# A change to a kernel

A Trainium2 kernel in Tile for eight cores. Each change is traced through the code before it is run; then its result is given, and at the end why.

## The inputs

From the reference program:

~~~python
kernel_name = 'mk_xattn_ffn_d1_seqx_r4_42dba7'
~~~

The reference program's inputs, by name, type and shape, before any split over the cores:

~~~text
x: bfloat16 [4, 512, 512]
ctx_2048: bfloat16 [4, 512, 512]
L0_xattn_q_w: bfloat16 [512, 2048]
L0_xattn_q_b: bfloat16 [2048]
L0_xattn_k_w: bfloat16 [512, 2048]
L0_xattn_k_b: bfloat16 [2048]
L0_xattn_v_w: bfloat16 [512, 2048]
L0_xattn_v_b: bfloat16 [2048]
L0_xattn_ki_w: bfloat16 [512, 2048]
L0_xattn_ki_b: bfloat16 [2048]
L0_xattn_vi_w: bfloat16 [512, 2048]
L0_xattn_vi_b: bfloat16 [2048]
L0_xattn_o_w: bfloat16 [2048, 512]
L0_xattn_o_b: bfloat16 [512]
L0_xattn_nq_s: bfloat16 [2048]
L0_xattn_nkt_s: bfloat16 [2048]
L0_xattn_nki_s: bfloat16 [2048]
L0_ffn_w1: bfloat16 [1408, 512]
L0_ffn_w2: bfloat16 [512, 1408]
L0_ffn_w3: bfloat16 [1408, 512]
~~~

## The kernel

This version passes the check below.

~~~python
import math
from contextlib import ExitStack
import concourse.bass as bass
import concourse.tile as tile
from concourse import mybir
from concourse.libnrt import (
    PhysicalAddress,
    get_dma_mask_from_physical,
    logical_to_physical_core_id,
)
BF = mybir.dt.bfloat16
F32 = mybir.dt.float32
ALU = mybir.AluOpType
ACT = mybir.ActivationFunctionType
AX = mybir.AxisListType
ET = mybir.EngineType
P = 128
NH = 8
MAGIC = 12582912.0
SAFE = 76.0
GROUP = [list(range(8))]
def input_shard_spec():
    pair = ("core_a", "core_b")
    every = ("core_a", "core_b", "hbm")
    spec = {
        "x": (pair, None, None),
        "ctx_2048": (pair, None, None),
        "L0_xattn_o_w": ("hbm", None),
        "L0_ffn_w1": (every, None),
        "L0_ffn_w3": (every, None),
        "L0_ffn_w2": (every, None),
    }
    for n in ("q", "k", "v", "ki", "vi"):
        spec[f"L0_xattn_{n}_w"] = (None, "hbm")
        spec[f"L0_xattn_{n}_b"] = ("hbm",)
    for n in ("nq_s", "nkt_s", "nki_s"):
        spec[f"L0_xattn_{n}"] = ("hbm",)
    return spec
def _target(arm, rank):
    base = arm.logical - arm.logical % 8
    phys = logical_to_physical_core_id(base + rank, arm.node_id_4)
    pa = PhysicalAddress.from_phys(phys, node_id=arm.node_id_4)
    return pa, get_dma_mask_from_physical(int(arm) % 128, phys)
def kernel(tc, ins, outs):
    nc = tc.nc
    with ExitStack() as es:
        _body(tc, nc, ins, outs[0], es)
def _body(tc, nc, ins, out, es):
    x = ins["x"]
    ctx = ins["ctx_2048"]
    W = {n: ins[f"L0_xattn_{n}_w"] for n in ("q", "k", "v", "ki", "vi", "o")}
    w1, w2, w3 = ins["L0_ffn_w1"], ins["L0_ffn_w2"], ins["L0_ffn_w3"]
    hh = nc.sync.partition_id() & 1
    cp = es.enter_context(tc.sbuf_pool(name="const", bufs=1))
    wp = es.enter_context(tc.sbuf_pool(name="work", bufs=2))
    absr = cp.tile([1, 8, 4], F32, name="absr")
    wall = cp.tile([P, 8, 2112], BF, name="wall")
    ssr = cp.tile([P, 8], F32, name="ssr")
    colr = cp.tile([P, 4], F32, name="colr")
    por = [cp.tile([P, 512], F32, name=f"por{i}") for i in range(2)]
    fin = [cp.tile([P, 7, 256], BF, name=f"fin{i}") for i in range(4)]
    es.enter_context(tc.manual_schedule(engines={ET.PE, ET.Activation, ET.DVE, ET.Pool}))
    ones = cp.tile([P, P], BF, name="ones")
    nc.vector.memset(ones[:], 1.0)
    zeros = cp.tile([P, 64], BF, name="zeros")
    nc.vector.memset(zeros[:], 0.0)
    ident = cp.tile([P, P], BF, name="ident")
    nc.gpsimd.memset(ident[:], 0.0)
    nc.gpsimd.affine_select(
        out=ident[:], in_=ident[:], compare_op=ALU.not_equal, fill=1.0,
        base=0, pattern=[[-1, P]], channel_multiplier=1)
    onesf = cp.tile([P, P], F32, name="onesf")
    nc.vector.memset(onesf[:], 1.0)
    epsb = cp.tile([P, 5], F32, name="epsb")
    nc.vector.memset(epsb[:, 0:1], 1e-5)
    nc.vector.memset(epsb[:, 1:2], 2048 * 1e-6)
    nc.vector.memset(epsb[:, 2:3], math.log(2048.0 / math.sqrt(128.0)))
    nc.vector.memset(epsb[:, 3:4], -MAGIC)
    nc.vector.memset(epsb[:, 4:5], MAGIC)
    mhalf = cp.tile([P, 1], F32, name="mhalf")
    nc.vector.memset(mhalf[:], -0.5)
    ind = cp.tile([P, 4, 2], BF, name="ind")
    nc.vector.memset(ind[:, 0:2, 0:1], 1.0)
    nc.vector.memset(ind[:, 0:2, 1:2], 0.0)
    nc.vector.memset(ind[:, 2:4, 0:1], 0.0)
    nc.vector.memset(ind[:, 2:4, 1:2], 1.0)
    nc.vector.memset(ind[0:1, 2, 0:1], 1.0)
    nc.vector.memset(ind[0:1, 2, 1:2], 0.0)
    for f in fin[:3]:
        nc.vector.memset(f[:], 0.0)
    nc.scalar.preload_act_table_set("natural_log_exp_and_others")
    vec = cp.tile([64, P], BF, name="vec")
    for i, n in ((2, "ki_b"), (5, "nq_s"), (7, "nki_s"), (1, "k_b"), (6, "nkt_s"),
                 (0, "q_b"), (3, "v_b"), (4, "vi_b")):
        (nc.scalar if i in (2, 5, 7, 1) else nc.gpsimd).dma_start(
            out=vec[8 * i:8 * i + 8, :],
            in_=ins[f"L0_xattn_{n}"].rearrange("(h p) -> h p", p=P))
    cx = cp.tile([P, 4, 512], BF, name="cx", tag="cx")
    for i in range(2):
        nc.sync.dma_start(
            out=cx[:, 2 * i:2 * i + 2, :],
            in_=ctx[0, i * 256:(i + 1) * 256].rearrange("(t p) d -> p t d", p=P))
    wt = {}
    def loadw(n, a, b):
        if n not in wt:
            wt[n] = cp.tile([P, 4, 1024], BF, name=f"w{n}", tag=f"w{n}")
        nc.sync.dma_start(out=wt[n][:, :, a:b], in_=W[n].rearrange("(c p) n -> p c n", p=P)[:, :, a:b])
    xs = cp.tile([P, 4, 512], BF, name="xs")
    def loadx(i, off):
        nc.sync.dma_start(
            out=xs[:].rearrange("p (t s) d -> p s t d", s=2)[:, i],
            in_=x[0, bass.ds(off, 256), :].rearrange("(t p) d -> p t d", p=P))
    for a, b in ((0, 256), (256, 512)):
        loadw("ki", a, b)
        loadw("k", a, b)
    loadx(0, hh * 256)
    loadw("ki", 512, 768)
    loadw("k", 512, 768)
    loadx(1, 256 - hh * 256)
    loadw("ki", 768, 1024)
    loadw("k", 768, 1024)
    loadw("q", 0, 512)
    loadw("q", 512, 1024)
    n1 = cp.tile([P, 2, 512], BF, name="n1")
    n3 = cp.tile([P, 2, 512], BF, name="n3")
    n2 = cp.tile([64, 1408], BF, name="n2")
    nc.sync.dma_start(out=n1[:, 0, :], in_=w1[0:128, :])
    nc.sync.dma_start(out=n1[0:48, 1, :], in_=w1[128:176, :])
    nc.sync.dma_start(out=n3[:, 0, :], in_=w3[0:128, :])
    nc.sync.dma_start(out=n3[0:48, 1, :], in_=w3[128:176, :])
    nc.sync.dma_start(out=n2[:], in_=w2[:, :])
    for n in ("vi", "v"):
        loadw(n, 0, 512)
        loadw(n, 512, 1024)
    ow = cp.tile([P, NH, 512], BF, name="ow")
    nc.sync.dma_start(out=ow[:], in_=W["o"].rearrange("(h p) n -> p h n", p=P))
    ob = cp.tile([P, 512], BF, name="ob")
    nc.sync.dma_start(out=ob[:], in_=ins["L0_xattn_o_b"][:].partition_broadcast(P))
    kT = cp.tile([P, NH, 512], BF, name="kT", tag="kT")
    qT = cp.tile([P, NH, 512], BF, name="qT")
    aTA = cp.tile([P, NH, 256], BF, name="aTA")
    sso = cp.tile([P, 8], F32, name="sso")
    cT = cp.tile([P, 4, 512], BF, name="cT", tag="cT")
    xT = cp.tile([P, 4, 512], BF, name="xT", tag="xT")
    vA = cp.tile([P, 3, NH, 129], BF, name="vA")
    vM = cp.tile([P, NH, 258], BF, name="vM")
    mean = cp.tile([P, 4], F32, name="mean")
    mean127 = cp.tile([P, 4], F32, name="mean127")
    wr = cp.tile([P, 2112], BF, name="wr")
    wm = cp.tile([P, 2112], BF, name="wm")
    xb = cp.tile([P, 2, 512], F32, name="xb", tag="xn")
    nc.gpsimd.memset(fin[3][:], 0.0)
    nc.gpsimd.memset(vA[:, :, :, 128:129], 1.0)
    nc.gpsimd.memset(vM[:, :, 0:129], 0.0)
    nc.gpsimd.memset(vM[0:1, :, 128:129], 1.0)
    nc.gpsimd.memset(vM[:, :, 257:258], 1.0)
    nc.gpsimd.memset(vM[0:1, :, 257:258], 0.0)
    cc = es.enter_context(tc.collective(
        replica_groups=GROUP,
        shared_outs=[absr[:], wall[:], ssr[:], colr[:]] + [b[:] for b in por + fin],
        sems=10,
    ))
    s_abs, s_w, s_ss, s_col, s_p0, s_p1, *s_fin = cc.sems
    s_po = (s_p0, s_p1)
    def to_pair(buf_out, buf_in, sem):
        for arm in tc.SwitchCoreId([ET.Pool], n=128):
            pa, mask = _target(arm, (arm.logical % 8) ^ 1)
            cc.remote_dma(
                buf_out, buf_in, remote_sem=sem, pid=pa.pnc,
                routing_id=pa.rid, dma_engine_mask=mask,
            )
    def from_pair(buf_out, sem):
        cc.wait_inc(sem, 16, acquire=[buf_out])
    def to_rank0(i, buf_in):
        for arm in tc.SwitchCoreId([ET.Pool], n=128):
            me = arm.logical % 8
            if me:
                pa, mask = _target(arm, 0)
                cc.remote_dma(fin[i][:, me - 1, :], buf_in, remote_sem=s_fin[i], pid=pa.pnc,
                              routing_id=pa.rid, dma_engine_mask=mask)
            else:
                total = sum(
                    bin(get_dma_mask_from_physical(
                        logical_to_physical_core_id(arm.logical + r, arm.node_id_4),
                        int(arm) % 128)).count("1")
                    for r in range(1, 8))
                cc.wait_inc(s_fin[i], total, acquire=[fin[i][:]])
    def stats(src, dst):
        st = wp.tile([P, 6], F32, name="bst")
        nc.vector.bn_stats(st[:], src)
        nc.vector.bn_aggr(dst, st[:])
    with tc.psum_pool(name="ps1", bufs=1, reuse_waits="tile") as pp:
        def bank(name="mm"):
            return pp.tile([P, 512], F32, name=name, tag="mm", bufs=5)
        def tbank(shape, name):
            return pp.tile(shape, BF, name=name, tag="tp", bufs=2)
        def transpose_tokens(src, dst, t, pt, evac=None):
            for c in range(4):
                nc.tensor.transpose(pt[:, c, :], src[:, t, c * P:(c + 1) * P], ident[:])
            evac = evac or (nc.vector.tensor_copy if t % 2 else nc.scalar.copy)
            evac(dst[:, :, t * P:(t + 1) * P], pt[:])
        warm = pp.tile([P, P], F32, name="warm", tag="ss", bufs=1)
        def keep_warm(n):
            for i in range(n):
                nc.tensor.matmul(warm[:], ones[:], ones[:], start=True, stop=True)
        keep_warm(26)
        for t in range(4):
            transpose_tokens(cx, cT, t, pp.tile([P, 4, P], BF, name="ptc", tag="mm", bufs=5))
        keep_warm(6)
        pv = tbank([P, 64], "pv")
        nc.tensor.transpose(pv[:], vec[:], ident[0:64, 0:64])
        vecT = cp.tile([P, 8, 8], F32, name="vecT")
        nc.vector.tensor_copy(vecT[:].rearrange("p a b -> p (a b)"), pv[:])
        QB, KB, KIB = vecT[:, 0], vecT[:, 1], vecT[:, 2]
        vb = cp.tile([P, 8], F32, name="vb")
        bnd = cp.tile([P, 3], BF, name="bnd")
        sk = cp.tile([P, 3, 8], F32, name="sk")
        nc.vector.tensor_mul(sk[:, 0], vecT[:, 5], vecT[:, 7])
        nc.vector.tensor_mul(sk[:, 1], vecT[:, 5], vecT[:, 6])
        nc.vector.tensor_mul(sk[:, 2], sk[:, 1], vecT[:, 1])
        nc.vector.tensor_add(vb[:], vecT[:, 3], vecT[:, 4])
        nc.vector.tensor_reduce(bnd[:, 0:1], sk[:, 0:2].rearrange("p a b -> p (a b)"), AX.X, ALU.max,
                                apply_absolute_value=True)
        xn = cp.tile([P, 4, 512], BF, name="xn", tag="xn")
        mv1 = cp.tile([P, 4, 2], F32, name="mv1")
        rs1 = cp.tile([P, 4], F32, name="rs1")
        sqs = {}
        pss = pp.tile([P, 8, NH], F32, name="pss", tag="ss", bufs=1)
        nc.tensor.matmul(pss[:].rearrange("p t h -> p (t h)"), ones[:], zeros[:], start=True, stop=False, skip_group_check=True)
        def proj_k(h):
            ps = bank()
            hs = slice(h * P, (h + 1) * P)
            for c in range(4):
                nc.tensor.matmul(ps[:, 0:257], wt["ki"][:, c, hs], cT[:, c, 0:257],
                                 start=c == 0, stop=c == 3)
            for c in range(4):
                nc.tensor.matmul(ps[:, 257:512], wt["k"][:, c, hs], cT[:, c, 257:512],
                                 start=c == 0, stop=c == 3)
            kps[h] = ps
        kps = {}
        def square_k(h):
            ps = kps[h]
            sq = wp.tile([P, 512], BF, name="sq", bufs=5)
            nc.scalar.activation(sq[:, 0:257], ps[:, 0:257], ACT.Square, bias=KIB[:, h:h + 1])
            nc.scalar.activation(sq[:, 257:512], ps[:, 257:512], ACT.Square, bias=KB[:, h:h + 1])
            if h < 4:
                nc.scalar.activation(kT[:, h, 257:512], ps[:, 257:512], ACT.Identity,
                                     bias=sk[:, 2, h:h + 1], scale=sk[:, 1, h:h + 1])
            sqs[h] = sq
        def scale_k(h):
            ps = kps[h]
            nc.vector.tensor_scalar(kT[:, h, 0:257], ps[:, 0:257], KIB[:, h:h + 1],
                                    sk[:, 0, h:h + 1], ALU.add, ALU.mult)
            if h >= 4:
                nc.vector.tensor_scalar(kT[:, h, 257:512], ps[:, 257:512], KB[:, h:h + 1],
                                        sk[:, 1, h:h + 1], ALU.add, ALU.mult)
        def proj_q(h):
            ps = bank()
            hs = slice(h * P, (h + 1) * P)
            for c in range(4):
                nc.tensor.matmul(ps[:], wt["q"][:, c, hs], xT[:, c, :], start=c == 0, stop=c == 3)
            sq = wp.tile([P, 512], BF, name="sq", bufs=5)
            nc.scalar.activation(sq[:], ps[:], ACT.Square, bias=QB[:, h:h + 1])
            nc.vector.tensor_scalar(qT[:, h, :], ps[:], QB[:, h:h + 1], None, ALU.add)
            sqs[h] = sq
        def sumsq(h, o):
            for t in range(4):
                nc.tensor.matmul(pss[:, o + t, h:h + 1], sqs[h][:, t * P:(t + 1) * P], ones[:, 0:1],
                                 start=False, stop=h == NH - 1, skip_group_check=True)
        cen = cp.tile([P, 4, 512], BF, name="cen", tag="cx")
        cmb = cp.tile([P, 4, 3], BF, name="cmb")
        def token_means():
            pm = bank("pm")
            for c in range(4):
                for t in range(4):
                    nc.tensor.matmul(pm[:, 2 * c:2 * c + 2], cx[:, t, c * P:(c + 1) * P], ind[:, t, :],
                                     start=t == 0, stop=t == 3)
            pmv = pm[:, 0:8].rearrange("p (c k) -> p c k", k=2)
            nc.vector.tensor_scalar(cmb[:, :, 0], pmv[:, :, 0], 1.0 / 257, None, ALU.mult)
            nc.vector.tensor_scalar(cmb[:, :, 2], pmv[:, :, 1], 1.0 / 255, None, ALU.mult)
        def centre(c):
            for j, (a, b) in enumerate(((0, 257), (257, 512))):
                nc.vector.tensor_scalar(cen[:, c, a:b], cT[:, c, a:b], cmb[:, c, 2 * j:2 * j + 1],
                                        None, ALU.subtract)
        def weight_transpose(k):
            if k < 2:
                src = (n1, n3)[k]
                pt = tbank([P, 4, 176], "ptw")
                for c in range(4):
                    nc.tensor.transpose(pt[:, c, 0:128], src[:, 0, c * P:(c + 1) * P], ident[:])
                for c in range(4):
                    nc.tensor.transpose(pt[:, c, 128:176], src[0:48, 1, c * P:(c + 1) * P], ident[0:48, 0:48])
            else:
                pt = tbank([P, 11, 64], "ptw2")
                for j in range(11):
                    nc.tensor.transpose(pt[:, j, :], n2[:, j * P:(j + 1) * P], ident[0:64, 0:64])
            nc.scalar.activation(wm[:, k * 704:(k + 1) * 704], pt[:].rearrange("p c f -> p (c f)"),
                                 ACT.Abs, accum_out=ab[:, k:k + 1])
            nc.vector.tensor_copy(wr[:, k * 704:(k + 1) * 704], pt[:].rearrange("p c f -> p (c f)"))
        ab = cp.tile([P, 4], F32, name="ab")
        abo = cp.tile([1, 4], F32, name="abo")
        nc.vector.memset(ab[:], 0.0)
        LAG = 3
        def turn_x(t, evac):
            transpose_tokens(xn, xT, t, tbank([P, 4, P], "pt"), evac)
        def x_stats(t):
            for i in (t, t + 2):
                stats(xs[:, i, :], mv1[:, i, :])
        def normalise():
            nc.scalar.activation(rs1[:], mv1[:, :, 1], ACT.Ln, bias=epsb[:, 0:1])
            nc.scalar.activation(rs1[:], rs1[:], ACT.Exp, scale=-0.5)
            for t, eng in ((0, nc.vector), (1, nc.vector), (2, nc.vector), (3, nc.vector)):
                eng.tensor_scalar(
                    xn[:, t, :], xs[:, t, :], mv1[:, t, 0:1], rs1[:, t:t + 1], ALU.subtract, ALU.mult)
        for h in range(NH):
            proj_k(h)
            if h >= LAG:
                sumsq(h - LAG, 0)
            if h == 0:
                x_stats(0)
            if h < 5:
                square_k(h)
            if h == 3:
                normalise()
            if h < 4:
                scale_k(h)
            if h == 1:
                x_stats(1)
            if h == 6:
                turn_x(0, nc.scalar.copy)
                turn_x(1, nc.vector.tensor_copy)
                square_k(5)
                scale_k(4)
        turn_x(2, nc.scalar.copy)
        turn_x(3, nc.vector.tensor_copy)
        token_means()
        scale_k(5)
        for h in (6, 7):
            square_k(h)
            scale_k(h)
        thr = cp.tile([P, 4], F32, name="thr")
        nthr = cp.tile([P, 4], F32, name="nthr")
        def share_mean():
            pab = bank("pab")
            nc.tensor.matmul(pab[:, 0:4], onesf[:], ab[:], start=True, stop=True)
            nc.vector.tensor_copy(abo[:], pab[0:1, 0:4])
            inc = cc.remote_dma_broadcast_einops(absr[:], abo[:], remote_sem=s_abs, repeat="R p f -> S p R f")
            cc.wait_inc(s_abs, inc, acquire=[absr[:]])
        def thresholds():
            pam = bank("pam")
            nc.tensor.matmul(pam[:, 0:32], onesf[0:1, :], absr[:].rearrange("p r f -> p (r f)"),
                             start=True, stop=True)
            nc.vector.tensor_reduce(mean[:], pam[:, 0:32].rearrange("p (r f) -> p f r", f=4), AX.X, ALU.add)
            nc.vector.tensor_scalar(mean[:], mean[:], 1.0 / (1408 * 512), 1e-5, ALU.mult, ALU.max)
            nc.vector.tensor_scalar(thr[:], mean[:], 0.5 * (1 + 2.0 ** -20), None, ALU.mult)
            nc.vector.tensor_scalar(nthr[:], mean[:], -0.5 * (1 + 2.0 ** -20), None, ALU.mult)
            nc.vector.tensor_scalar(mean127[:], mean[:], 0.5 / 127.0, None, ALU.mult)
        def ternary(k):
            ks = slice(k * 704, (k + 1) * 704)
            nc.scalar.activation(wm[:, ks], wr[:, ks], ACT.Sign, bias=nthr[:, k:k + 1])
            nc.scalar.activation(wr[:, ks], wr[:, ks], ACT.Sign, bias=thr[:, k:k + 1])
            nc.gpsimd.tensor_tensor(wm[:, ks], wm[:, ks], wr[:, ks], ALU.add)
        for h in range(NH):
            proj_q(h)
            if h == 0:
                for k in range(NH - LAG, NH):
                    sumsq(k, 0)
            if h >= LAG:
                sumsq(h - LAG, 4)
            if h in (1, 2, 3):
                weight_transpose(h - 1)
            if h == 4:
                share_mean()
            if 1 <= h < 5:
                centre(h - 1)
            if h == 5:
                nc.vector.tensor_copy(cmb[:, :, 1:2], cen[:, :, 256:257])
                nc.vector.memset(cen[:, :, 256:257], 0.0)
        def scale_qk(eng, h):
            eng.tensor_tensor(kT[:, h, :], kT[:, h, :], rb[:, 0, :], ALU.mult)
            eng.tensor_tensor(qT[:, h, :], qT[:, h, :], rb[:, 1, :], ALU.mult)
        pc = bank("pc")
        def const_values(n, a, b):
            o = 0 if n == "vi" else 16
            w = b - a
            for h in range(NH):
                hs = slice(h * P, (h + 1) * P)
                for c in range(4):
                    nc.tensor.matmul(pc[:, o + w * h:o + w * h + w], wt[n][:, c, hs], cmb[:, c, a:b],
                                     start=c == 0, stop=c == 3)
        def proj_v(t, bank, between=None):
            n = "vi" if t < 2 else "v"
            dst = (vA[:, 0, :, 0:128], vA[:, 1, :, 0:128], vM[:, :, 129:257], vA[:, 2, :, 0:128])[t]
            for hf in range(2):
                ps = bank()
                for c in range(4):
                    nc.tensor.matmul(ps[:], cen[:, c, t * P:(t + 1) * P],
                                     wt[n][:, c, hf * 512:(hf + 1) * 512], start=c == 0, stop=c == 3)
                src = ps[:].rearrange("p (b d) -> p b d", d=P)
                (nc.scalar.copy if hf else nc.vector.tensor_copy)(dst[:, hf * 4:hf * 4 + 4], src)
                if between and not hf:
                    between()
        sumsq(NH - 3, 4)
        sumsq(NH - 2, 4)
        const_values("vi", 0, 2)
        sumsq(NH - 1, 4)
        own_ss = cp.tile([P, 8], F32, name="own_ss")
        hmax = cp.tile([P, 8], F32, name="hmax")
        nc.vector.tensor_reduce(own_ss[:], pss[:], AX.X, ALU.add)
        nc.vector.tensor_copy(sso[:, 0:4], own_ss[:, 0:4])
        nc.vector.tensor_copy(sso[:, 4:8:2], own_ss[:, 5:8:2])
        nc.vector.tensor_copy(sso[:, 5:8:2], own_ss[:, 4:8:2])
        to_pair(ssr[:], sso[:], s_ss)
        nc.vector.tensor_reduce(hmax[:], pss[:], AX.X, ALU.max)
        from_pair(ssr[:], s_ss)
        pcv = pc[:, 0:16].rearrange("p (h k) -> p h k", k=2)
        cv = cp.tile([P, 8], F32, name="cv")
        v256 = cp.tile([P, 8], BF, name="v256")
        nc.vector.tensor_copy(v256[:], pcv[:, :, 1])
        thresholds()
        rt = cp.tile([P, 8], F32, name="rt")
        rtb = cp.tile([P, 8], BF, name="rtb")
        rb = cp.tile([P, 2, 512], BF, name="rb")
        def rms():
            nc.vector.tensor_add(rt[:], ssr[:], own_ss[:])
            nc.scalar.activation(rt[:], rt[:], ACT.Ln, bias=epsb[:, 1:2])
            nc.scalar.activation(rtb[:], rt[:], ACT.Exp, scale=-0.5)
            for t in range(2):
                nc.gpsimd.tensor_tensor(xb[:, t, :], xs[:, 2 * t, :], ob[:], ALU.add)
            nc.gpsimd.tensor_tensor(hmax[:], hmax[:], rtb[:], ALU.mult)
            nc.gpsimd.tensor_tensor(hmax[:], hmax[:], rtb[:], ALU.mult)
        proj_v(0, bank, rms)
        p8s = []
        for i in range(2):
            p8 = bank("p8")
            for h in range(4):
                nc.tensor.matmul(p8[0:1, h * P:(h + 1) * P], v256[:, 4 * i + h:4 * i + h + 1], ident[:],
                                 start=True, stop=True)
            p8s.append(p8)
        for i in range(2):
            pb = bank("pb")
            for t in range(4):
                nc.tensor.matmul(pb[:, t * P:(t + 1) * P], rtb[:, 4 * i + t:4 * i + t + 1].to_broadcast([P, P]),
                                 ident[:], start=True, stop=True)
            (nc.vector.tensor_copy if i else nc.scalar.copy)(rb[:, i, :], pb[:])
        ternary(0)
        for i in range(2):
            nc.scalar.copy(vM[0:1, 4 * i:4 * i + 4, 0:128],
                           p8s[i][0:1, :].rearrange("p (h d) -> p h d", d=P))
        const_values("v", 2, 3)
        ternary(1)
        nc.vector.tensor_add(cv[:], vb[:], pcv[:, :, 0])
        nc.vector.tensor_add(cv[:], cv[:], pc[:, 16:24])
        chl = cp.tile([P, 8, 2], BF, name="chl")
        nc.vector.tensor_copy(chl[:, :, 0], cv[:])
        nc.vector.tensor_sub(chl[:, :, 1], cv[:], chl[:, :, 0])
    escale = 2048.0 / math.sqrt(128.0)
    aTB = cp.tile([P, NH, 512], BF, name="aTB", tag="wvi")
    rec = cp.tile([P, NH, 4, 2], F32, name="rec")
    x2 = cp.tile([P, 2, 512], F32, name="x2", tag="cx")
    poo = cp.tile([P, 2, 512], F32, name="poo", tag="wki")
    xcs = cp.tile([P, 2, 512], F32, name="xcs", tag="xT")
    xqs = cp.tile([P, 2, 2, 512], BF, name="xqs", tag="cT")
    am = cp.tile([P, 2], F32, name="am")
    st4 = cp.tile([P, 2, 4], F32, name="st4")
    sqj = cp.tile([P, 512], BF, name="sqj")
    mx = cp.tile([P, 2], F32, name="mx")
    qsc = cp.tile([P, 2], F32, name="qsc")
    sc = cp.tile([P, 2, 2], F32, name="sc")
    def flip(pt, u, evac=nc.scalar.copy):
        h, half = u % NH, u // NH
        for qc in range(2):
            nc.tensor.transpose(pt[:, qc, :], ohs[u][:, qc, :], ident[:])
        dst = aTB[:, h, bass.ds(guard[0], 256)] if half else aTA[:, h, :]
        evac(dst, pt[:, 0:2].rearrange("p t q -> p (t q)"))
    def const_row(ps):
        for j in range(4):
            for k in range(2):
                nc.tensor.matmul(ps[:, j * P:(j + 1) * P], hl[:, k, j:j + 1].to_broadcast([P, P]),
                                 ident[:], start=j + k == 0, stop=False, skip_group_check=True)
    def oproj(ps, s, heads=range(NH), const=False):
        aT = (aTA, aTB)[s // 2]
        if const:
            const_row(ps)
        for h in heads:
            nc.tensor.matmul(ps, aT[:, h, (s % 2) * P:(s % 2 + 1) * P], ow[:, h, :],
                             start=h == 0 and s % 2 == 1, stop=h == NH - 1, skip_group_check=True)
    def send_partial(t, ps):
        nc.scalar.copy(poo[:, t, :], ps)
        to_pair(por[t][:], poo[:, t, :], s_po[t])
        from_pair(por[t][:], s_po[t])
    def chain0():
        xt, xc = x2[:, 0, :], xcs[:, 0, :]
        mv, rs = st4[:, 0, 0:2], st4[:, 0, 3:4]
        a, q = am[:, 0:1], qsc[:, 0:1]
        stats(xt, mv)
        yield
        nc.gpsimd.tensor_scalar(rs, mv[:, 1:2], 1e-5, None, ALU.add)
        nc.gpsimd.tensor_tensor(rs, rs, mhalf[:], ALU.pow)
        yield
        nc.scalar.activation(xc, xt, ACT.Identity, bias=mv[:, 0:1], scale=-1.0)
        yield
        nc.vector.tensor_reduce(mx[:, 0:1], xc, AX.X, ALU.max, apply_absolute_value=True)
        yield
        nc.vector.tensor_scalar(a, mx[:, 0:1], rs, 1e-5, ALU.mult, ALU.max)
        nc.vector.reciprocal(q, a)
        nc.vector.tensor_scalar(q, q, rs, -127.0, ALU.mult, ALU.mult)
        yield
        nc.vector.tensor_scalar(xc, xc, q, MAGIC, ALU.mult, ALU.add)
        nc.vector.tensor_scalar(xqs[:, 0, 0, :], xc, MAGIC, None, ALU.subtract)
        nc.vector.tensor_scalar(sc[:, 0, :], mean127[:, 0:2], a, None, ALU.mult)
        yield
    def chain(t):
        xt, xc = x2[:, t, :], xcs[:, t, :]
        sm, nm, ssx, rs = (st4[:, t, i:i + 1] for i in range(4))
        a, q = am[:, t:t + 1], qsc[:, t:t + 1]
        nc.vector.scalar_tensor_tensor(xt, xt, 0.0, por[t][:], ALU.add, ALU.add, accum_out=sm)
        yield
        nc.vector.tensor_scalar(nm, sm, -1.0 / 512, None, ALU.mult)
        nc.vector.tensor_scalar(xc, xt, nm, None, ALU.add)
        nc.scalar.activation(sqj[:], xt, ACT.Square, bias=nm, accum_out=ssx)
        nc.vector.tensor_reduce(mx[:, t:t + 1], xc, AX.X, ALU.max, apply_absolute_value=True)
        nc.gpsimd.tensor_scalar(rs, ssx, 1.0 / 512, 1e-5, ALU.mult, ALU.add)
        nc.gpsimd.tensor_tensor(rs, rs, mhalf[:], ALU.pow)
        yield
        nc.vector.tensor_scalar(a, mx[:, t:t + 1], rs, 1e-5, ALU.mult, ALU.max)
        nc.vector.reciprocal(q, a)
        nc.vector.tensor_scalar(q, q, rs, 127.0, ALU.mult, ALU.mult)
        nc.vector.tensor_scalar(xc, xc, q, MAGIC, ALU.mult, ALU.add)
        nc.vector.tensor_scalar(xqs[:, 0, t, :], xc, MAGIC, None, ALU.subtract)
        nc.vector.tensor_scalar(sc[:, t, :], mean127[:, 0:2], a, None, ALU.mult)
        yield
    xqTs = {}
    def transpose_in(t, pt):
        for c in range(4):
            nc.tensor.transpose(pt[:, c, :], xqs[:, 0, t, c * P:(c + 1) * P], ident[:])
        xqT = xqs[:, 1, t, :].rearrange("p (c q) -> p c q", q=P)
        nc.scalar.copy(xqT, pt[:])
        xqTs[t] = xqT
    hl = cp.tile([P, 2, 4], BF, name="hl")
    PTs, ohs, tmps, late, guard = {}, {}, {}, [], []
    def finish_values():
        if late:
            u, qc, avv, r = late.pop()
            nc.vector.tensor_tensor(tmps[u][:, qc], avv[:, :, 0:128],
                                    r.rearrange("p (a o) -> p a o", o=1).to_broadcast([P, 2, P]), ALU.mult)
            if qc:
                (nc.vector if u == NU - 1 else nc.gpsimd).tensor_tensor(
                    ohs[u][:], tmps[u][:, :, 0], tmps[u][:, :, 1], ALU.add)
    NU = 2 * NH
    with tc.psum_pool(name="ps2", bufs=1, reuse_waits="tile") as pp:
        def scores(u):
            h, half = u % NH, u // NH
            PTs[u] = wp.tile([P, 4, 256], BF, name="PT", bufs=3)
            s2 = pp.tile([P, 4, 256], F32, name="s2", tag="s", bufs=2)
            for kc in range(4):
                nc.tensor.matmul(s2[:, kc, :], kT[:, h, kc * P:(kc + 1) * P],
                                 qT[:, h, half * 256:half * 256 + 256], start=True, stop=True)
            nc.scalar.activation(PTs[u][:], s2[:], ACT.Exp, scale=escale)
        def values(u, qc):
            h, half = u % NH, u // NH
            if qc == 0:
                ohs[u] = wp.tile([P, 2, P], BF, name="oh", bufs=4)
                tmps[u] = wp.tile([P, 2, 2, P], F32, name="tmp", bufs=2)
            PT = PTs[u]
            qs = slice(qc * P, (qc + 1) * P)
            av = pp.tile([P, 512], F32, name="av", tag="av", bufs=3)
            mm = lambda o, k, v, **kw: nc.tensor.matmul(o, PT[:, k, qs], v, skip_group_check=True, **kw)
            mm(av[:, 0:258], 2, vM[:, h, :], start=True, stop=False)
            mm(av[:, 0:129], 0, vA[:, 0, h, :], start=False, stop=False)
            mm(av[:, 0:129], 1, vA[:, 1, h, :], start=False, stop=False)
            mm(av[:, 129:258], 3, vA[:, 2, h, :], start=False, stop=True)
            avv = av[:, 0:258].rearrange("p (a b) -> p a b", a=2)
            r = rec[:, h, 2 * half + qc, :]
            nc.vector.reciprocal(r, avv[:, :, 128])
            finish_values()
            late.append((u, qc, avv, r))
        def small(name):
            return pp.tile([P, 512], F32, name=name, tag="av", bufs=3)
        col = cp.tile([P, 4], F32, name="col")
        def const_col():
            pr = small("pr")
            for j in range(4):
                for h in range(NH):
                    nc.tensor.matmul(pr[:, 2 * j:2 * j + 2], ow[:, h, j * P:(j + 1) * P], chl[:, h, :],
                                     start=h == 0, stop=h == NH - 1)
            prs = cp.tile([P, 8], F32, name="prs")
            nc.vector.tensor_copy(prs[:], pr[:, 0:8])
            prv = prs[:].rearrange("p (j k) -> p j k", k=2)
            nc.vector.tensor_add(col[:], prv[:, :, 0], prv[:, :, 1])
            to_pair(colr[:], col[:], s_col)
        def const_split():
            nc.vector.tensor_add(col[:], col[:], colr[:])
            nc.vector.tensor_copy(hl[:, 0, :], col[:])
            nc.vector.tensor_sub(hl[:, 1, :], col[:], hl[:, 0, :])
        bm = cp.tile([1, 4], F32, name="bm")
        spare = cp.tile([1, 1], mybir.dt.int32, name="spare")
        def bound_rows():
            pb = small("pbnd")
            for i in range(3):
                nc.tensor.matmul(pb[0:1, i * P:(i + 1) * P], bnd[:, i:i + 1], ident[:], start=True, stop=True)
            nc.vector.tensor_reduce(bm[:, 0:3], pb[0:1, 0:3 * P].rearrange("p (a b) -> p a b", a=3),
                                    AX.X, ALU.max)
            nc.gpsimd.tensor_tensor(bm[:, 3:4], bm[:, 0:1], bm[:, 0:1], ALU.mult)
            nc.gpsimd.tensor_tensor(bm[:, 3:4], bm[:, 3:4], bm[:, 1:2], ALU.mult)
            nc.gpsimd.tensor_tensor(bm[:, 3:4], bm[:, 3:4], bm[:, 2:3], ALU.mult)
            nc.gpsimd.tensor_scalar(bm[:, 3:4], bm[:, 3:4], (SAFE / escale) ** 2, -256.0, ALU.is_lt, ALU.mult)
            nc.gpsimd.tensor_scalar(spare[:], bm[:, 3:4], 256.0, None, ALU.add)
        def guarded():
            qm = cp.tile([P, 2], F32, name="qm")
            qr = cp.tile([P, 2], F32, name="qr")
            qp = cp.tile([P, 512], BF, name="qp", tag="n1")
            qt = cp.tile([P, 4, P], BF, name="qt", tag="n3")
            qo = cp.tile([P, P], F32, name="qo")
            qb = cp.tile([P, P], BF, name="qb")
            def head(h):
                for qc in range(4):
                    q0 = qc * P
                    s1 = pp.tile([P, 512], F32, name="s1", tag="av", bufs=3)
                    nc.tensor.matmul(s1[:], qT[:, h, q0:q0 + P], kT[:, h, :], start=True, stop=True)
                    for i, (a, b) in enumerate(((0, 257), (257, 512))):
                        nc.vector.tensor_reduce(qm[:, i:i + 1], s1[:, a:b], AX.X, ALU.max)
                    nc.vector.tensor_scalar(qm[:], qm[:], -escale, None, ALU.mult)
                    for i, (a, b) in enumerate(((0, 257), (257, 512))):
                        nc.scalar.activation(qp[:, a:b], s1[:, a:b], ACT.Exp, scale=escale, bias=qm[:, i:i + 1])
                    pt = pp.tile([P, 4, P], BF, name="ptg", tag="tp", bufs=1)
                    for kc in range(4):
                        nc.tensor.transpose(pt[:, kc, :], qp[:, kc * P:(kc + 1) * P], ident[:])
                    nc.scalar.copy(qt[:], pt[:])
                    av = pp.tile([P, 512], F32, name="avg", tag="av", bufs=3)
                    mm = lambda o, k, v, **kw: nc.tensor.matmul(o, qt[:, k, :], v, skip_group_check=True, **kw)
                    mm(av[:, 0:258], 2, vM[:, h, :], start=True, stop=False)
                    mm(av[:, 0:129], 0, vA[:, 0, h, :], start=False, stop=False)
                    mm(av[:, 0:129], 1, vA[:, 1, h, :], start=False, stop=False)
                    mm(av[:, 129:258], 3, vA[:, 2, h, :], start=False, stop=True)
                    avv = av[:, 0:258].rearrange("p (a b) -> p a b", a=2)
                    nc.vector.reciprocal(qr[:], avv[:, :, 128])
                    nc.vector.tensor_scalar(qo[:], avv[:, 0, 0:128], qr[:, 0:1], None, ALU.mult)
                    nc.vector.scalar_tensor_tensor(qb[:], avv[:, 1, 0:128], qr[:, 1:2], qo[:], ALU.mult, ALU.add)
                    pf = pp.tile([P, 4, P], BF, name="ptf", tag="tp", bufs=1)
                    nc.tensor.transpose(pf[:, 0, :], qb[:], ident[:])
                    aT = (aTA, aTB)[qc // 2]
                    nc.scalar.copy(aT[:, h, (qc % 2) * P:(qc % 2 + 1) * P], pf[:, 0, :])
            with tc.If(guard[0] != 0):
                with tc.For_i(0, NH, 1) as i:
                    head(i)
        def vbank():
            return small("pv")
        scale_qk(nc.vector, 0)
        proj_v(1, vbank)
        scale_qk(nc.vector, 1)
        scores(0)
        const_col()
        nc.vector.tensor_reduce(bnd[:, 1:3], hmax[:].rearrange("p (a b) -> p a b", a=2), AX.X, ALU.max)
        scale_qk(nc.vector, 2)
        scale_qk(nc.vector, 3)
        ternary(2)
        proj_v(2, vbank)
        inc_w = cc.remote_dma_broadcast_einops(wall[:], wm[:], remote_sem=s_w, repeat="R p f -> S p R f")
        from_pair(colr[:], s_col)
        bound_rows()
        scores(1)
        scale_qk(nc.vector, 4)
        scale_qk(nc.vector, 5)
        scores(2)
        proj_v(3, vbank)
        for h in (6, 7):
            scale_qk(nc.vector, h)
        ch0 = chain0()
        for u in range(NU):
            if u == NH + 2:
                finish_values()
                guarded()
            if 2 <= u and u + 1 < NU:
                scores(u + 1)
            if u + 1 == NU:
                pC = pp.tile([P, 4, 256], F32, name="pC", tag="s", bufs=2)[:, 0:2].rearrange("p a b -> p (a b)")
                oproj(pC, 3, range(5))
            values(u, 0)
            if u > 1:
                pt = pp.tile([P, 2, P], BF, name="pt", tag="tp", bufs=1)
                flip(pt, u - 2, nc.vector.tensor_copy if u < NH and u % 2 == 0 else nc.scalar.copy)
            if u + 2 == NU:
                nc.scalar.preload_act_table_set("silu_and_others")
            values(u, 1)
            if u == 5:
                const_split()
            if u == 7:
                guard.append(nc.values_load(
                    spare[:], min_val=0, max_val=256,
                    skip_runtime_bounds_check_because="a comparison gives 0 or 1, so this is 0 or 256"))
            if u == 8:
                cc.wait_inc(s_w, inc_w, acquire=[wall[:]])
            if u == NH + 2:
                pA = small("pA")
                oproj(pA[:], 1)
                nc.scalar.copy(poo[:, 0, :], pA[:])
                to_pair(por[0][:], poo[:, 0, :], s_po[0])
            if u == NH + 3:
                from_pair(por[0][:], s_po[0])
                nc.gpsimd.tensor_tensor(xb[:, 0, :], xb[:, 0, :], por[0][:], ALU.add)
                pB = small("pB")
                oproj(pB[:], 0, const=True)
                nc.vector.tensor_add(x2[:, 0, :], xb[:, 0, :], pB[:])
            if u in (11, 12, 13):
                next(ch0)
            if u >= 14:
                finish_values()
            if u == 14:
                next(ch0)
                next(ch0)
        next(ch0)
        def last_flip(u, tag):
            flip(pp.tile([P, 4, P], BF, name="pt", tag=tag, bufs=3 if tag == "av" else 1), u)
        last_flip(NU - 2, "tp")
        pD = small("pD")
        oproj(pC, 3, (5,))
        oproj(pD[:], 2, range(6), const=True)
        oproj(pC, 3, (6,))
        oproj(pD[:], 2, (6,))
        last_flip(NU - 1, "av")
        transpose_in(0, pp.tile([P, 4, P], BF, name="pt", tag="tp", bufs=1))
        oproj(pC, 3, (7,))
        send_partial(1, pC)
        oproj(pD[:], 2, (7,))
        nc.vector.tensor_add(x2[:, 1, :], xb[:, 1, :], pD[:])
    with tc.psum_pool(name="ps3", bufs=1, reuse_waits="tile") as pp:
        def bank(name="mm"):
            return pp.tile([P, 512], F32, name=name, tag="mm", bufs=6)
        def tbank(shape, name):
            return pp.tile(shape, BF, name=name, tag="tp", bufs=2)
        yos = cp.tile([P, 2, 512], BF, name="yos", tag="kT")
        hus, hms, hqs, gs = {}, {}, {}, {}
        def up_mm(t, nb, between=None):
            rr = slice(2 * nb, 2 * nb + 2)
            g1, g3 = bank("g1"), bank("g3")
            for g, o in ((g1, 0), (g3, 704)):
                for c in range(4):
                    nc.tensor.matmul(g[:, 0:352], xqTs[t][:, c, :],
                                     wall[:, rr, o + c * 176:o + (c + 1) * 176],
                                     start=c == 0, stop=c == 3)
                if between and o == 0:
                    between()
            if nb == 0:
                hus[t] = cp.tile([P, 1408], F32, name="hu", tag=("wv", "wk")[t])
                hms[t] = wp.tile([P, 4], F32, name="hm")
            gs[t, nb] = g1, g3
        def up_silu(t, nb):
            g1, g3 = gs[t, nb]
            sl = wp.tile([P, 352], F32, name="sl", bufs=3)
            nc.scalar.activation(sl[:], g1[:, 0:352], ACT.Silu, scale=sc[:, t, 0:1])
            gs[t, nb] = sl, g3
        def up_mul(t, nb):
            sl, g3 = gs[t, nb]
            nc.vector.tensor_mul(hus[t][:, nb * 352:(nb + 1) * 352], sl[:], g3[:, 0:352])
        def up_max(t, nb):
            hslice = hus[t][:, nb * 352:(nb + 1) * 352]
            nc.vector.tensor_reduce(hms[t][:, nb:nb + 1], hslice, AX.X, ALU.max, apply_absolute_value=True)
        cos = {}
        def chain_mid(t):
            hu = hus[t]
            ha = wp.tile([P, 1], F32, name="ha")
            hs = wp.tile([P, 1], F32, name="hs")
            co = wp.tile([P, 1], F32, name="co")
            nc.vector.tensor_reduce(ha[:], hms[t][:], AX.X, ALU.max)
            nc.vector.tensor_scalar(ha[:], ha[:], sc[:, t, 1:2], 1e-5, ALU.mult, ALU.max)
            nc.vector.reciprocal(hs[:], ha[:])
            nc.vector.tensor_scalar(hs[:], hs[:], sc[:, t, 1:2], 127.0, ALU.mult, ALU.mult)
            if not t:
                hqs[2] = cp.tile([P, 2, 1408], BF, name="hq", tag="wq")
            hq = hqs[2][:, t]
            for a, b in ((0, 512), (512, 1024), (1024, 1408)):
                if t and a == 1024:
                    nc.scalar.activation(hu[:, a:b], hu[:, a:b], ACT.Identity, bias=epsb[:, 4:5], scale=hs[:])
                    nc.scalar.activation(hq[:, a:b], hu[:, a:b], ACT.Identity, bias=epsb[:, 3:4])
                    continue
                nc.vector.tensor_scalar(hu[:, a:b], hu[:, a:b], hs[:], MAGIC, ALU.mult, ALU.add)
                if t:
                    nc.vector.tensor_scalar(hq[:, a:b], hu[:, a:b], MAGIC, None, ALU.subtract)
            nc.vector.tensor_mul(co[:], ha[:], mean127[:, 2:3])
            cos[t] = co
            hqs[t] = hq
        def late_round(a, b):
            if a == 512:
                nc.gpsimd.tensor_scalar(hqs[0][:, a:b], hus[0][:, a:b], MAGIC, None, ALU.subtract)
            else:
                nc.scalar.activation(hqs[0][:, a:b], hus[0][:, a:b], ACT.Identity, bias=epsb[:, 3:4])
        hqTs = cp.tile([P, 2, 11, P], BF, name="hqTs")
        def transpose_mid(t):
            for a, b in ((0, 4), (4, 8), (8, 11)):
                pt = tbank([P, 4, P], "pth") if a < 8 else pp.tile([P, 4, P], BF, name="pth", tag="mm", bufs=6)
                for j in range(a, b):
                    nc.tensor.transpose(pt[:, j - a, :], hqs[t][:, j * P:(j + 1) * P], ident[:])
                nc.scalar.copy(hqTs[:, t, a:b, :], pt[:, 0:b - a, :])
        outv = out[:].flatten_outer_dims().rearrange("(r t p) d -> t p r d", t=2, p=P)
        def down(t, i, a, b):
            py = bank("py")
            for j in range(11):
                nc.tensor.matmul(
                    py[:, 0:b - a], hqTs[:, t, j, :],
                    wall[:, a // 64:b // 64, 1408 + j * 64:1408 + (j + 1) * 64],
                    start=j == 0, stop=j == 10)
            yo = yos[:, t, a:b]
            if i:
                nc.vector.scalar_tensor_tensor(yo, py[:, 0:b - a], cos[t][:], x2[:, t, a:b], ALU.mult, ALU.add)
            else:
                yf = wp.tile([P, 256], F32, name="yf", tag="tmp", bufs=2)
                nc.scalar.mul(yf[:], py[:, 0:b - a], cos[t][:])
                nc.gpsimd.tensor_tensor(yo, yf[:], x2[:, t, a:b], ALU.add)
            to_rank0(i, yo)
            stores.append((t, i, a, b))
        stores = []
        ch1 = chain(1)
        next(ch1)
        up_mm(0, 0)
        up_silu(0, 0)
        next(ch1)
        up_mul(0, 0)
        up_mm(0, 1)
        up_silu(0, 1)
        next(ch1)
        up_mul(0, 1)
        up_max(0, 0)
        up_mm(0, 2)
        up_silu(0, 2)
        up_mul(0, 2)
        up_max(0, 1)
        up_mm(0, 3, lambda: transpose_in(1, tbank([P, 4, P], "pt")))
        up_silu(0, 3)
        up_mul(0, 3)
        up_max(0, 2)
        up_max(0, 3)
        chain_mid(0)
        for nb in range(4):
            up_mm(1, nb)
            up_silu(1, nb)
            if nb < 3:
                late_round((0, 512, 1024)[nb], (512, 1024, 1408)[nb])
            up_mul(1, nb)
            if nb:
                up_max(1, nb - 1)
        up_max(1, 3)
        transpose_mid(0)
        down(0, 0, 0, 256)
        chain_mid(1)
        down(0, 1, 256, 512)
        transpose_mid(1)
        down(1, 2, 0, 256)
        down(1, 3, 256, 512)
        for arm in tc.SwitchCoreId([ET.SP], n=128):
            if arm.logical % 8 == 0:
                for t, i, a, b in stores:
                    nc.sync.dma_start(out=outv[t, :, 0, a:b], in_=yos[:, t, a:b])
                    nc.sync.dma_start(out=outv[t, :, 1:8, a:b], in_=fin[i][:])
~~~

## The check

Each version is built for the chip and then run in the instruction-level simulator with its race detector on. The run must end, and the outputs must be finite and agree with the reference within bounds. A version can fail by a data race, a semaphore race, a deadlock, NaN or inf, wrong values, a read of memory that it has not written, or a refusal by the build. The simulator fills memory that was never written with NaN and refuses most reads of bytes that still belong to an earlier tile. Tile gives a tile its slot at its first write; tiles of one tag take their slots in the order in which the code first writes them, while other ready work may be reordered; a deadlock over slots is found when the kernel is built.

## Change 1, to the kernel above

~~~diff
--- before.py
+++ after.py
@@ -79,6 +79,8 @@
     nc.vector.memset(epsb[:, 4:5], MAGIC)
     mhalf = cp.tile([P, 1], F32, name="mhalf")
     nc.vector.memset(mhalf[:], -0.5)
+    mone = cp.tile([P, 1], F32, name="mone")
+    nc.vector.memset(mone[:], -1.0)
     ind = cp.tile([P, 4, 2], BF, name="ind")
     nc.vector.memset(ind[:, 0:2, 0:1], 1.0)
     nc.vector.memset(ind[:, 0:2, 1:2], 0.0)
@@ -430,13 +432,11 @@
             nc.gpsimd.tensor_tensor(hmax[:], hmax[:], rtb[:], ALU.mult)
             nc.gpsimd.tensor_tensor(hmax[:], hmax[:], rtb[:], ALU.mult)
         proj_v(0, bank, rms)
-        p8s = []
-        for i in range(2):
-            p8 = bank("p8")
-            for h in range(4):
-                nc.tensor.matmul(p8[0:1, h * P:(h + 1) * P], v256[:, 4 * i + h:4 * i + h + 1], ident[:],
-                                 start=True, stop=True)
-            p8s.append(p8)
+        p8 = tbank([NH, P], "p8")
+        nc.tensor.transpose(p8[:], v256[:], ident[:])
+        v8 = cp.tile([NH, P], BF, name="v8")
+        nc.scalar.copy(v8[:], p8[:])
+        nc.sync.dma_start(out=vM[0:1, :, 0:128].rearrange("o h d -> (o h) d"), in_=v8[:])
         for i in range(2):
             pb = bank("pb")
             for t in range(4):
@@ -444,9 +444,6 @@
                                  ident[:], start=True, stop=True)
             (nc.vector.tensor_copy if i else nc.scalar.copy)(rb[:, i, :], pb[:])
         ternary(0)
-        for i in range(2):
-            nc.scalar.copy(vM[0:1, 4 * i:4 * i + 4, 0:128],
-                           p8s[i][0:1, :].rearrange("p (h d) -> p h d", d=P))
         const_values("v", 2, 3)
         ternary(1)
         nc.vector.tensor_add(cv[:], vb[:], pcv[:, :, 0])
@@ -465,6 +462,8 @@
     st4 = cp.tile([P, 2, 4], F32, name="st4")
     sqj = cp.tile([P, 512], BF, name="sqj")
     mx = cp.tile([P, 2], F32, name="mx")
+    mids = cp.tile([P, 2, 1], F32, name="mids")
+    hms = {}
     qsc = cp.tile([P, 2], F32, name="qsc")
     sc = cp.tile([P, 2, 2], F32, name="sc")
     def flip(pt, u, evac=nc.scalar.copy):
@@ -475,9 +474,8 @@
         evac(dst, pt[:, 0:2].rearrange("p t q -> p (t q)"))
     def const_row(ps):
         for j in range(4):
-            for k in range(2):
-                nc.tensor.matmul(ps[:, j * P:(j + 1) * P], hl[:, k, j:j + 1].to_broadcast([P, P]),
-                                 ident[:], start=j + k == 0, stop=False, skip_group_check=True)
+            nc.tensor.matmul(ps[:, j * P:(j + 1) * P], sel[:, j:j + 1].to_broadcast([2 * 4, P]),
+                             hlT[:], start=j == 0, stop=False, skip_group_check=True)
     def oproj(ps, s, heads=range(NH), const=False):
         aT = (aTA, aTB)[s // 2]
         if const:
@@ -489,10 +487,26 @@
         nc.scalar.copy(poo[:, t, :], ps)
         to_pair(por[t][:], poo[:, t, :], s_po[t])
         from_pair(por[t][:], s_po[t])
+    FLOOR = 1e-5 * math.sqrt(1e-5)
+    def scales(t):
+        rs, a, s1 = st4[:, t, 3:4], am[:, t:t + 1], sc[:, t, 1:2]
+        nc.gpsimd.tensor_scalar(a, mx[:, t:t + 1], rs, 1e-5, ALU.mult, ALU.max)
+        nc.gpsimd.tensor_tensor(sc[:, t, :], mean127[:, 0:2], a.to_broadcast([P, 2]), ALU.mult)
+        nc.gpsimd.tensor_scalar(mids[:, t, 0:1], s1, mean127[:, 2:3], 127.0, ALU.mult, ALU.mult)
+        hms[t] = cp.tile([P, 5], F32, name=f"hm{t}")
+        nc.gpsimd.tensor_tensor(hms[t][:, 4:5], s1, mone[:], ALU.pow)
+        nc.gpsimd.tensor_scalar(hms[t][:, 4:5], hms[t][:, 4:5], 1e-5, None, ALU.mult)
+    def quantise(t):
+        xc, q = xcs[:, t, :], qsc[:, t:t + 1]
+        nc.vector.tensor_scalar(xc, xc, q, MAGIC, ALU.mult, ALU.add)
+        nc.vector.tensor_scalar(xqs[:, 0, t, :], xc, MAGIC, None, ALU.subtract)
+    def quant_scale(t, sign):
+        q = qsc[:, t:t + 1]
+        nc.vector.tensor_scalar(q, mx[:, t:t + 1], FLOOR, sign / 127.0, ALU.max, ALU.mult)
+        nc.vector.reciprocal(q, q)
     def chain0():
         xt, xc = x2[:, 0, :], xcs[:, 0, :]
         mv, rs = st4[:, 0, 0:2], st4[:, 0, 3:4]
-        a, q = am[:, 0:1], qsc[:, 0:1]
         stats(xt, mv)
         yield
         nc.gpsimd.tensor_scalar(rs, mv[:, 1:2], 1e-5, None, ALU.add)
@@ -502,18 +516,14 @@
         yield
         nc.vector.tensor_reduce(mx[:, 0:1], xc, AX.X, ALU.max, apply_absolute_value=True)
         yield
-        nc.vector.tensor_scalar(a, mx[:, 0:1], rs, 1e-5, ALU.mult, ALU.max)
-        nc.vector.reciprocal(q, a)
-        nc.vector.tensor_scalar(q, q, rs, -127.0, ALU.mult, ALU.mult)
+        quant_scale(0, -1.0)
         yield
-        nc.vector.tensor_scalar(xc, xc, q, MAGIC, ALU.mult, ALU.add)
-        nc.vector.tensor_scalar(xqs[:, 0, 0, :], xc, MAGIC, None, ALU.subtract)
-        nc.vector.tensor_scalar(sc[:, 0, :], mean127[:, 0:2], a, None, ALU.mult)
+        quantise(0)
+        scales(0)
         yield
     def chain(t):
         xt, xc = x2[:, t, :], xcs[:, t, :]
         sm, nm, ssx, rs = (st4[:, t, i:i + 1] for i in range(4))
-        a, q = am[:, t:t + 1], qsc[:, t:t + 1]
         nc.vector.scalar_tensor_tensor(xt, xt, 0.0, por[t][:], ALU.add, ALU.add, accum_out=sm)
         yield
         nc.vector.tensor_scalar(nm, sm, -1.0 / 512, None, ALU.mult)
@@ -522,13 +532,9 @@
         nc.vector.tensor_reduce(mx[:, t:t + 1], xc, AX.X, ALU.max, apply_absolute_value=True)
         nc.gpsimd.tensor_scalar(rs, ssx, 1.0 / 512, 1e-5, ALU.mult, ALU.add)
         nc.gpsimd.tensor_tensor(rs, rs, mhalf[:], ALU.pow)
-        yield
-        nc.vector.tensor_scalar(a, mx[:, t:t + 1], rs, 1e-5, ALU.mult, ALU.max)
-        nc.vector.reciprocal(q, a)
-        nc.vector.tensor_scalar(q, q, rs, 127.0, ALU.mult, ALU.mult)
-        nc.vector.tensor_scalar(xc, xc, q, MAGIC, ALU.mult, ALU.add)
-        nc.vector.tensor_scalar(xqs[:, 0, t, :], xc, MAGIC, None, ALU.subtract)
-        nc.vector.tensor_scalar(sc[:, t, :], mean127[:, 0:2], a, None, ALU.mult)
+        quant_scale(t, 1.0)
+        quantise(t)
+        scales(t)
         yield
     xqTs = {}
     def transpose_in(t, pt):
@@ -538,6 +544,9 @@
         nc.scalar.copy(xqT, pt[:])
         xqTs[t] = xqT
     hl = cp.tile([P, 2, 4], BF, name="hl")
+    hlT = cp.tile([8, P], BF, name="hlT")
+    sel = cp.tile([8, 4], BF, name="sel")
+    nc.gpsimd.tensor_tensor(sel[:], ident[0:8, 0:4], ident[0:8, 4:8], ALU.add)
     PTs, ohs, tmps, late, guard = {}, {}, {}, [], []
     def finish_values():
         if late:
@@ -593,14 +602,13 @@
             nc.vector.tensor_add(col[:], col[:], colr[:])
             nc.vector.tensor_copy(hl[:, 0, :], col[:])
             nc.vector.tensor_sub(hl[:, 1, :], col[:], hl[:, 0, :])
+            pt = pp.tile([8, P], BF, name="pth", tag="tp", bufs=1)
+            nc.tensor.transpose(pt[:], hl[:].rearrange("p k j -> p (k j)"), ident[:])
+            nc.scalar.copy(hlT[:], pt[:])
         bm = cp.tile([1, 4], F32, name="bm")
         spare = cp.tile([1, 1], mybir.dt.int32, name="spare")
         def bound_rows():
-            pb = small("pbnd")
-            for i in range(3):
-                nc.tensor.matmul(pb[0:1, i * P:(i + 1) * P], bnd[:, i:i + 1], ident[:], start=True, stop=True)
-            nc.vector.tensor_reduce(bm[:, 0:3], pb[0:1, 0:3 * P].rearrange("p (a b) -> p a b", a=3),
-                                    AX.X, ALU.max)
+            nc.gpsimd.tensor_reduce(bm[:, 0:3], bnd[:], AX.C, ALU.max)
             nc.gpsimd.tensor_tensor(bm[:, 3:4], bm[:, 0:1], bm[:, 0:1], ALU.mult)
             nc.gpsimd.tensor_tensor(bm[:, 3:4], bm[:, 3:4], bm[:, 1:2], ALU.mult)
             nc.gpsimd.tensor_tensor(bm[:, 3:4], bm[:, 3:4], bm[:, 2:3], ALU.mult)
@@ -658,14 +666,11 @@
         proj_v(2, vbank)
         inc_w = cc.remote_dma_broadcast_einops(wall[:], wm[:], remote_sem=s_w, repeat="R p f -> S p R f")
         from_pair(colr[:], s_col)
-        bound_rows()
         scores(1)
         scale_qk(nc.vector, 4)
         scale_qk(nc.vector, 5)
         scores(2)
         proj_v(3, vbank)
-        for h in (6, 7):
-            scale_qk(nc.vector, h)
         ch0 = chain0()
         for u in range(NU):
             if u == NH + 2:
@@ -683,6 +688,11 @@
             if u + 2 == NU:
                 nc.scalar.preload_act_table_set("silu_and_others")
             values(u, 1)
+            if u in (0, 2):
+                finish_values()
+                scale_qk(nc.vector, 6 + u // 2)
+            if u == 3:
+                bound_rows()
             if u == 5:
                 const_split()
             if u == 7:
@@ -730,7 +740,7 @@
         def tbank(shape, name):
             return pp.tile(shape, BF, name=name, tag="tp", bufs=2)
         yos = cp.tile([P, 2, 512], BF, name="yos", tag="kT")
-        hus, hms, hqs, gs = {}, {}, {}, {}
+        hus, hqs, gs = {}, {}, {}
         def up_mm(t, nb, between=None):
             rr = slice(2 * nb, 2 * nb + 2)
             g1, g3 = bank("g1"), bank("g3")
@@ -743,7 +753,6 @@
                     between()
             if nb == 0:
                 hus[t] = cp.tile([P, 1408], F32, name="hu", tag=("wv", "wk")[t])
-                hms[t] = wp.tile([P, 4], F32, name="hm")
             gs[t, nb] = g1, g3
         def up_silu(t, nb):
             g1, g3 = gs[t, nb]
@@ -762,10 +771,9 @@
             ha = wp.tile([P, 1], F32, name="ha")
             hs = wp.tile([P, 1], F32, name="hs")
             co = wp.tile([P, 1], F32, name="co")
-            nc.vector.tensor_reduce(ha[:], hms[t][:], AX.X, ALU.max)
-            nc.vector.tensor_scalar(ha[:], ha[:], sc[:, t, 1:2], 1e-5, ALU.mult, ALU.max)
+            hj = wp.tile([P, 5], F32, name="hj")
+            nc.vector.tensor_scalar(hj[:], hms[t][:], 1.0 / 127, None, ALU.mult, ALU.max, accum_out=ha[:])
             nc.vector.reciprocal(hs[:], ha[:])
-            nc.vector.tensor_scalar(hs[:], hs[:], sc[:, t, 1:2], 127.0, ALU.mult, ALU.mult)
             if not t:
                 hqs[2] = cp.tile([P, 2, 1408], BF, name="hq", tag="wq")
             hq = hqs[2][:, t]
@@ -777,7 +785,7 @@
                 nc.vector.tensor_scalar(hu[:, a:b], hu[:, a:b], hs[:], MAGIC, ALU.mult, ALU.add)
                 if t:
                     nc.vector.tensor_scalar(hq[:, a:b], hu[:, a:b], MAGIC, None, ALU.subtract)
-            nc.vector.tensor_mul(co[:], ha[:], mean127[:, 2:3])
+            nc.vector.tensor_mul(co[:], ha[:], mids[:, t, :])
             cos[t] = co
             hqs[t] = hq
         def late_round(a, b):
@@ -818,7 +826,6 @@
         up_mul(0, 0)
         up_mm(0, 1)
         up_silu(0, 1)
-        next(ch1)
         up_mul(0, 1)
         up_max(0, 0)
         up_mm(0, 2)
~~~

### Trace

1. The hunks in order.
 - New `mone` [128,1] F32.
 - `p8s` (two "mm" banks, eight matmuls) becomes one "tp" transpose into `p8` [8,128], a copy to `v8`, and an SP DMA into `vM[0:1, :, 0:128]`. The two late scalar copies go.
 - New `mids` [128,2,1]; `hms` moves up to the body.
 - `const_row` uses `sel` [8,4] and `hlT` [8,128].
 - New `scales`, `quantise`, `quant_scale`; `chain0` and `chain` are rewritten, and one `next(ch1)` goes.
 - `const_split` gains a "tp" tile `pth`, a transpose and a copy.
 - `bound_rows` uses a Pool reduce along `AX.C` and moves to u == 3.
 - `scale_qk` for 6 and 7 moves to u == 0 and u == 2, each behind a `finish_values()`.
 - `hms[t]` becomes [128,5]; `chain_mid` gets `hj`, an `accum_out`, and `mids`.

2. `nc.tensor.transpose(p8[:], v256[:], ident[:])`: `v256` is [128,8] BF, the output is [8,128] BF, and `ident` is [128,128]. The output dtype equals the input's, as a PE transpose requires. Element [h,d] is `v256[d,h]`, which the old matmul put at column h*128+d of row 0. The innermost run has 128 elements, even and aligned. `tbank` has two slots; the earlier "ptw" and "pt" tiles all have their evacuations written before this point, so no slot cycle forms. `v8` is copied by ScalarE from PSUM to SBUF, which is legal.

3. The DMA: `out=vM[0:1, :, 0:128].rearrange("o h d -> (o h) d")`. Does merging the partition axis with h misaddress? `vM` rows hold 8*258 = 2064 elements. The slice has o: step 2064 count 1, h: step 258 count 8, d: step 1 count 128. Since 258*8 = 2064, the merge is exact and gives [258,8],[1,128]. By flat indexing h = 0, 3, 7 start at 0, 774 and 1806, and the last element is 1933, all in partition 0. The Trainium skill's SBUF page demands a one-row step in dim 0 only for compute-engine operands. Its DMA page warns of later dims that step whole partitions, and of runs past the row. This pattern does neither: dim 0 steps less than one row. How a DMA lowers such a dim 0 is not stated, so a refusal or a misread remains possible. The source is 8 partitions by 128, so the shapes agree at (8,128).

4. Who orders that DMA? `nc.gpsimd.memset(vM[:, :, 0:129], 0.0)` is written earlier, and `mm(av[:, 0:258], 2, vM[:, h, :], ...)` later; Tile records both dependencies through the tensor. `proj_v(2, vbank)` writes columns 129 to 256, disjoint from 0 to 127. Column 128 keeps the memset 1.0. SP's earlier DMAs are loads that wait on no later work, and SP's final stores come after. The DMA waits only for ScalarE's copy, which waits for PE. No cycle appears.

5. `const_row`: lhsT is `sel[:, j:j+1]` broadcast to [8,128], rhs is `hlT` [8,128], so the output is [128,128]. `hlT[k*4+j, n]` equals `hl[n,k,j]`. `sel[r,j] = ident[r,j] + ident[r,4+j]` is 1 at r = j and r = j+4. Hence the row is hl[n,0,j]+hl[n,1,j], as before. For j = 0 `start` clears the whole bank's bits; j = 1, 2, 3 overwrite their own clear columns, and the eight head matmuls then add with `start` false for s = 0 and 2. Both `sel` operands start at partition 0 and are in SBUF, legal for Pool. `ident` is written long before.

6. `hlT` is written in `const_split` at u == 5 and first read by `oproj(pB[:], 0, const=True)` at u = 11. The "tp" tag has one slot: at u = 5 the `pt` of `flip(pt, 3, ...)` is evacuated by code before `const_split`, then `pth` takes the slot, and `nc.scalar.copy(hlT[:], pt[:])` precedes the u = 6 flip. PE waits for DVE's `hl`, DVE for `colr`, and Pool's `from_pair(colr[:], s_col)` is before the loop. The peer's send is in `const_col`, also earlier. No circular wait arises.

7. `nc.gpsimd.tensor_reduce(bm[:, 0:3], bnd[:], AX.C, ALU.max)`: [128,3] BF in SBUF to [1,3] F32 in SBUF. The Trainium skill's GPSIMD page names partition-axis reduction as Pool work. All three `bnd` columns are written by DVE before the loop (column 0 in ps1, columns 1 and 2 after `const_col`). `spare` is written at u == 3 and loaded at u == 7. Removing "pbnd" frees one "av" allocation and leaves no wait behind.

8. `scale_qk` moves: u = 0 gives head 6, u = 2 gives 6+1 = 7. `scores(6)` is issued at u = 5 and `scores(7)` at u = 6, so both scalings are earlier in the code. `guarded` is at u = 10. The extra `finish_values()` pops (0,0,1) style entries (u, qc = 1); then `values(u+1, 0)` finds `late` empty, skips, and appends. For u = 1 the entry stays and is popped in `values(2, 0)`. `ohs[0]` is complete before the flip at u = 2. The list never holds two entries.

9. Yields: `chain0` has six (stats, rs, xc, mx, `quant_scale`, last). Calls are u = 11, 12, 13, two at 14, one after: six. `chain` has two yields and two remaining `next(ch1)`. So `xqs[:, 0, 1, :]` exists before `transpose_in(1, ...)` in `up_mm(0, 3)`, and `sc[:, 0]` before `up_silu(0, 0)`.

10. Arithmetic of `quant_scale`: q = 1/(max(mx, FLOOR)*sign/127) = sign*127/max(mx, FLOOR). The old form is sign*127/max(mx, 1e-5/rs). Since rs is at most 1/sqrt(1e-5), 1e-5/rs is at least FLOOR; the two differ only for near-constant rows. The sign is -1 for chain0, whose `xc` is mean minus x, and +1 for chain. FLOOR keeps `reciprocal` off zero.

11. `scales` and `chain_mid`: with s1 = a*mean127[1], column 4 of `hms[t]` is 1e-5/s1, and s1 is positive because a is at least 1e-5 and mean at least 1e-5. `mids` = s1*mean127[2]*127. ha = max(hm, 1e-5/s1)/127, hs = 127/max(hm, 1e-5/s1), co = ha*mids = max(hm*s1, 1e-5)*mean127[2]. hs and co match the old results. `tensor_scalar(..., 1.0 / 127, None, ALU.mult, ALU.max, accum_out=ha[:])` needs `max` to be taken as the reduction. With scalar2 None no other use of op1 remains, but the Trainium skill does not give the builder's rule.

12. Unwritten reads: `hms[t]` columns 0 to 3 come from `up_max`, column 4 from Pool, all before `chain_mid(t)`. For t = 0 `scales(0)` is in the last `next(ch0)`; for t = 1 it is in the second `next(ch1)`. Names `hm0` and `hm1` differ, as `fin0` to `fin3` do, so they do not share a slot. `mone` is written at the start, and `pow` on Pool with a [128,1] operand has the same form as with `mhalf`. Pool's operands here are all SBUF.

13. Weighing: no certain fault was found. Riskiest is the `vM` DMA's merged dim 0, closed as far as the code allows by 8*258 = 2064, which keeps all eight runs in partition 0. Next are `accum_out` with `ALU.max` and `AX.C` on Pool. Were the build to object, it would be to one of these operands. The forecast is a pass.

Verdict before the run: it passes the check (chance of passing: 73 in 100).

### Result

The version was refused by the build.

~~~text
ValueError: I-856: neuron-cc cannot compile the DMA traced at kernel.py:515. Its destination access pattern on vM_199 is [[258, 8], [1, 128]] ([step, count] in elements, after Bass reshaped it to match the other side), starting at element 0. Dim 0 has a step of 258, but dim 0 on SB visits partitions, which are 2064 elements apart in this tensor. To stay inside one partition, make that partition dim 0 with a count of 1 and put the steps in later dims, for example tile[p : p + 1, :].rearrange("o (a b) -> o a b", b=...). To visit several partitions, step a multiple of 2064 elements, or issue one DMA for each step of dim 0.
~~~

## Trying a fix

The build refuses the destination [[258, 8], [1, 128]] on `vM`. `out=vM[0:1, :, 0:128].rearrange("o h d -> (o h) d")` folds the partition dim of count 1 into h, so h, with its step of 258 elements, becomes dim 0. In SBUF, dim 0 visits partitions, 8*258 = 2064 elements apart. Step 3 did that arithmetic and left a refusal open, but took staying inside partition 0 as enough. The new SP DMA of `v8` set this off. A repair has to spread eight source partitions along one destination row with a partition in dim 0 on both sides. Splitting the source as o, h, d instead would put its partition step in a later dim, which the Trainium skill's page on DMA warns mis-addresses. One DMA per head avoids both. The other printed loads keep p or h over whole partitions in dim 0.

~~~diff
--- before.py
+++ after.py
@@ -437,5 +437,6 @@
         v8 = cp.tile([NH, P], BF, name="v8")
         nc.scalar.copy(v8[:], p8[:])
-        nc.sync.dma_start(out=vM[0:1, :, 0:128].rearrange("o h d -> (o h) d"), in_=v8[:])
+        for h in range(NH):
+            nc.sync.dma_start(out=vM[0:1, h, 0:128], in_=v8[h:h + 1, :])
         for i in range(2):
             pb = bank("pb")
~~~

Each DMA now has shape [1, 128] on both sides, one partition in dim 0 and a contiguous run after it, so the refused pattern is gone. Eight transfers cover the same 1024 elements, disjoint from each other and from column 128, and Tile orders each after the memset and `v8` copy and before its reader. No space is added. What remains is a fault hidden so far, chiefly the Pool reduce over `AX.C` or `accum_out` with `ALU.max`; a pass is likelier. Chance of passing: 76 in 100.

The patched version passed the check.

The pass confirms that the refusal came from the destination pattern and that nothing else in change 1 fails the check, `AX.C` and `accum_out` included; the patched version was not run on a chip. The patch removes the fault itself: each destination now has a count of 1 in dim 0 and its run of 128 elements after it. It keeps the transpose and `v8`, but gives up the single DMA: eight small ones take its place.

## Why change 1 failed

The deciding rule is that dim 0 of an SBUF operand of a DMA selects partitions, so moves along one partition's row belong in later dims. The message states it, and the Trainium skill's page on DMA gives the ground: the DGE takes the partition from dim 0 only. Before the change, the two `nc.scalar.copy` calls on `vM[0:1, 4 * i:4 * i + 4, 0:128]` left the one-partition dim in front.

On a chip. The build refuses this version, so no program exists and nothing reaches a chip.

The trace in hindsight. Step 3 went wrong in its weighing. Its pattern and its range of elements were right, but it took flat indexing as support and held that a dim 0 that "steps less than one row" escapes the warnings of the DMA page. Its sentence that the lowering of such a dim 0 "is not stated" passed over what that page does say: where the partition comes from. With the partition taken from dim 0 alone, a count of 8 there cannot mean eight places inside one partition. Step 13 then leaned on the row length as if it closed the risk, though a step of 258 is no multiple of it.

Step 8 is loose: "(0,0,1) style entries" is no form the code uses; the entry popped after u = 0 is `(u, qc, avv, r)` with u = 0 and qc = 1. Its conclusion about `late` holds.

Step 4's "waits only for ScalarE's copy" is too narrow: the DMA also waits for Pool's earlier `nc.gpsimd.memset(vM[:, :, 0:129], 0.0)`, which adds no cycle. Step 6 is loose about `from_pair`: that wait is only declared and holds no engine, and it is DVE's read of `colr` in `const_split` that waits for the count.

Step 2 is loose about the old layout: "column h*128+d of row 0" holds only if the two `p8` banks are counted as one row. For heads 4 to 7 the column was (h-4)*128+d of the second bank. Its conclusion that the transpose gives the same values holds.

To carry over. When a change reshapes the SBUF side of a DMA, write out its [step, count] pairs and check that dim 0 is still the partition dim: a step that is a whole multiple of the row, or a count of 1. A merge of a one-partition dim into a free dim is sound in flat indexing but loses that dim.
